# Semaphore waits of the hand-synchronised conditional-projection and attention kernel: shared wait helpers replaced by direct waits on every engine queue

A Trainium2 kernel in raw Bass, reviewed for correctness before it was run.

## The reference

~~~python
import numpy as np
import jax
import jax.numpy as jnp
def _softmax(x, axis=-1):
    return jax.nn.softmax(x, axis=axis)
def _gelu(x):
    return jax.nn.gelu(x, approximate=True)
def _silu(x):
    return jax.nn.silu(x)
def _sigmoid(x):
    return jax.nn.sigmoid(x)
def _layernorm(x, axis=-1, eps=1e-05):
    m = jnp.mean(x, axis=axis, keepdims=True)
    v = jnp.var(x, axis=axis, keepdims=True)
    return (x - m) / jnp.sqrt(v + eps)
def _scatter_add(tgt, idx, src, axis=0):
    return tgt.at[idx].add(src)
def _segment_sum(src, seg, n):
    return jax.ops.segment_sum(src, seg, n)
kernel_name = 'mk_cond_resid_d2_seqx_r4_7fd898'
def setup_inputs(seed: int=0):
    np.random.seed(seed)
    _w = jnp.asarray
    def _rec_inputs():
        import jax
        import jax.numpy as jnp
        _rk = jax.random.key(seed)
        x = -7.109e-05 + 0.9999 * jax.random.normal(jax.random.fold_in(_rk, 1), (64, 64, 512), jnp.float32)
        _lenS = 64 - jax.random.randint(jax.random.fold_in(_rk, 7), (64,), 0, max(1, 64 // 4) + 1, jnp.int32)
        _lenS2 = 64 - jax.random.randint(jax.random.fold_in(_rk, 8), (64,), 0, max(1, 64 // 4) + 1, jnp.int32)
        itok_B_1_198 = jax.random.randint(jax.random.fold_in(_rk, 11), (64,), 1, 199, jnp.int32)
        cond_1 = jax.random.uniform(jax.random.fold_in(_rk, 12), (64, 1), jnp.float32, 0.0, 1.37214)
        return (x, itok_B_1_198, cond_1)
    x, itok_B_1_198, cond_1 = _rec_inputs()
    def _L0_cond_setup():
        import jax, jax.numpy as jnp
        import numpy as np
        B, C, T = (128, 64, 512)
        S, D = (200, 64)
        key = jax.random.key(seed)
        k1, k2, k3 = jax.random.split(key, 3)
        x = jax.random.normal(k1, (B, C, T), dtype=jnp.float32)
        conditions = jax.random.randint(k2, (B,), 0, S, dtype=jnp.int64)
        weights = jax.random.normal(k3, (S, C, D), dtype=jnp.float32) / jnp.sqrt(jnp.float32(C))
        return {'x': x, 'conditions': conditions, 'weights': weights}
    _L0_cond_all = _L0_cond_setup()
    _L0_cond_in = {k: v for k, v in _L0_cond_all.items() if k in ('weights',)}
    del _L0_cond_all
    def _L1_cond_setup():
        import jax, jax.numpy as jnp
        import numpy as np
        B, S, D_MODEL, NHEAD = (4, 512, 512, 16)
        HEAD_DIM = D_MODEL // NHEAD
        key = jax.random.key(seed)
        ks = jax.random.split(key, 6)
        scale = 1.0 / np.sqrt(D_MODEL)
        return {'hidden_states': jax.random.normal(ks[0], (B, S, D_MODEL), dtype=jnp.float32), 'attention_precision': jax.random.uniform(ks[1], (B, 1, 1), dtype=jnp.float32, minval=0.5, maxval=2.0), 'Wq': jax.random.normal(ks[2], (D_MODEL, D_MODEL), dtype=jnp.float32) * scale, 'Wk': jax.random.normal(ks[3], (D_MODEL, D_MODEL), dtype=jnp.float32) * scale, 'Wv': jax.random.normal(ks[4], (D_MODEL, D_MODEL), dtype=jnp.float32) * scale, 'Wo': jax.random.normal(ks[5], (D_MODEL, D_MODEL), dtype=jnp.float32) * scale}
    _L1_cond_all = _L1_cond_setup()
    _L1_cond_in = {k: v for k, v in _L1_cond_all.items() if k in ('Wq', 'Wk', 'Wv', 'Wo')}
    del _L1_cond_all
    return {'x': x, 'itok_B_1_198': itok_B_1_198, 'cond_1': cond_1, 'L0_cond_weights': _L0_cond_in['weights'], 'L1_cond_Wq': _L1_cond_in['Wq'], 'L1_cond_Wk': _L1_cond_in['Wk'], 'L1_cond_Wv': _L1_cond_in['Wv'], 'L1_cond_Wo': _L1_cond_in['Wo']}
def reference(x, itok_B_1_198, cond_1, L0_cond_weights, L1_cond_Wq, L1_cond_Wk, L1_cond_Wv, L1_cond_Wo):
    import jax
    import jax.numpy as jnp
    def _L0_cond_ref(x, conditions, weights):
        import jax, jax.numpy as jnp
        import numpy as np
        B, C, T = (128, 64, 512)
        S, D = (200, 64)
        w = weights[conditions]
        return jnp.einsum('bct,bcd->bdt', x, w)
    def _L1_cond_ref(hidden_states, attention_precision, Wq, Wk, Wv, Wo):
        import jax, jax.numpy as jnp
        import numpy as np
        B, S, D_MODEL, NHEAD = (4, 512, 512, 16)
        HEAD_DIM = D_MODEL // NHEAD
        b, s, _ = hidden_states.shape
        def proj(x, W):
            y = jnp.einsum('bsd,ed->bse', x, W)
            return y.reshape(b, s, NHEAD, HEAD_DIM).transpose(0, 2, 1, 3)
        q = proj(hidden_states, Wq)
        k = proj(hidden_states, Wk)
        v = proj(hidden_states, Wv)
        beta = jnp.minimum(attention_precision, 4.0)[:, None]
        q = q * beta
        scores = jnp.einsum('bhqd,bhkd->bhqk', q, k) / np.sqrt(HEAD_DIM)
        causal = jnp.tril(jnp.ones((s, s), dtype=bool))
        scores = jnp.where(causal, scores, jnp.finfo(scores.dtype).min)
        attn = jax.nn.softmax(scores, axis=-1)
        out = jnp.einsum('bhqk,bhkd->bhqd', attn, v)
        out = out.transpose(0, 2, 1, 3).reshape(b, s, D_MODEL)
        return jnp.einsum('bsd,ed->bse', out, Wo)
    x = x + _L0_cond_ref(x, itok_B_1_198, L0_cond_weights)
    x = x + _L1_cond_ref(x, cond_1[:, None, :], L1_cond_Wq, L1_cond_Wk, L1_cond_Wv, L1_cond_Wo)
    return x
_drawn_inputs = setup_inputs
def setup_inputs(seed=0):
    import zlib
    import numpy as np
    out = dict(_drawn_inputs(seed))
    spreads = {}
    factors = {}
    for name, (base, spread) in spreads.items():
        noise = np.random.default_rng([zlib.crc32(name.encode()), seed]).standard_normal(out[name].shape)
        drawn = base * np.exp(spread * noise) if base else spread * noise
        out[name] = jnp.asarray(drawn.astype(out[name].dtype))
    for name, factor in factors.items():
        out[name] = (out[name] * factor).astype(out[name].dtype)
    return out
~~~

## The kernel before

This version passed the check below.

~~~python
from contextlib import ExitStack
import concourse.bass as bass
from concourse import mybir
P = 128
F32 = mybir.dt.float32
F32R = mybir.dt.float32r
I32 = mybir.dt.int32
ALU = mybir.AluOpType
ACT = mybir.ActivationFunctionType
AX_X = mybir.AxisListType.X
MASKED = -3.0e38
BETA_MAX = 4.0
def cond_attention_kernel(nc, x, cond_index, precision, cond_w, wq, wk, wv, wo, out):
    B, S, D = x.shape
    NCOND = cond_w.shape[0]
    HD = 32
    HALF = P // 2
    C = D // P
    R = P // HD
    PAIRS = 4
    GB = 2 * PAIRS
    TOK = GB * S
    G = B // GB
    SLOTS = R * GB // 2
    INV_SQRT = float(HD) ** -0.5
    assert S == HALF and TOK == 512 and D == 512 and G >= 3
    PROLOGUE = ([f"wq{j}" for j in range(C)] + [f"wk{j}" for j in range(C)] + [f"l{p}" for p in range(PAIRS)]
                + [f"t{p}" for p in range(PAIRS)] + [f"wv{j}" for j in range(C)] + [f"wo{j}" for j in range(C)])
    TAIL = ["o0", "o1", "l0", "o2", "l1", "t0", "o3", "P0", "l2", "t1", "A0", "l3", "t2", "P1", "t3", "A1"]
    STEADY = ["q0", "k0", "q1", "k1", "q2", "k2", "q3", "k3", "v0", "v1", "v2", "v3"] + [s for s in TAIL if s[0] in "olt"]
    FIRST = [f for f in STEADY if f[0] != "o"]
    LAST = [f for f in STEADY if f[0] not in "lt"]
    EPILOGUE = [f"o{p}" for p in range(PAIRS)]
    class Section:
        def __init__(self, fills, base, g, first=False, last=False):
            self.at = {f: n for n, f in enumerate(fills)}
            self.base, self.g, self.first, self.last = base, g, first, last
        def bank(self, f):
            return self.at[f] % 2
        def before(self, f):
            return self.base + self.at[f] // 2
    n_pro, n_first, n_steady = len(PROLOGUE) // 2, len(FIRST) // 2, len(STEADY) // 2
    n_last = len(LAST) // 2
    prologue = Section(PROLOGUE, 0, None)
    section_first = Section(FIRST, n_pro, 0, first=True)
    def steady(g):
        return Section(STEADY, g * n_steady + (n_pro + n_first - n_steady), g)
    section_last = Section(LAST, (G - 1) * n_steady + (n_pro + n_first - n_steady), G - 1, last=True)
    epilogue = Section(EPILOGUE, section_last.base + n_last, G)
    x_v = x.rearrange("(g p b) s d -> g (b s) p d", p=PAIRS, b=2)
    out_v = out.rearrange("(g p b) s d -> g p (b s) d", p=PAIRS, b=2)
    idx_v = cond_index.rearrange("(o b) -> o b", o=1)
    w_chunks = {k: w.rearrange("(c p) d -> p c d", p=P) for k, w in (("wq", wq), ("wk", wk), ("wv", wv), ("wo", wo))}
    WEIGHTS = ("wq", "wk", "wv", "wo")
    with ExitStack() as ctx:
        def sb(name, shape, dt=F32):
            return ctx.enter_context(nc.sbuf_tensor(name, shape, dt))
        def psum(name, shape):
            return ctx.enter_context(nc.psum_tensor(name, shape, F32))
        def sem(name):
            return ctx.enter_context(nc.semaphore(name))
        x_sb = sb("x_sb", [P, PAIRS, D])
        x1 = sb("x1", [P, PAIRS, D])
        xres = sb("xres", [P, PAIRS, D])
        y = sb("y", [P, PAIRS, D])
        x1T_h = sb("x1T_h", [P, C, TOK], F32R)
        x1T_l = sb("x1T_l", [P, C, TOK], F32R)
        wT_h = {k: sb(k + "T_h", [P, C, D], F32R) for k in WEIGHTS}
        wT_l = {k: sb(k + "T_l", [P, C, D], F32R) for k in WEIGHTS}
        QT = sb("QT", [P, C, TOK])
        KT = sb("KT", [P, C, TOK])
        V = sb("V", [P, PAIRS, D])
        prob = sb("prob", [P, C, SLOTS, S])
        probT = sb("probT", [P, R // 2, 2, PAIRS // 2, 2, S])
        attnT_h = sb("attnT_h", [P, C, TOK], F32R)
        attnT_l = sb("attnT_l", [P, C, TOK], F32R)
        wblk = sb("wblk", [P, PAIRS, P])
        ident = sb("ident", [P, P])
        tri = sb("tri", [P, P])
        mask = sb("mask", [P, S])
        idx = sb("idx", [1, B], I32)
        beta = sb("beta", [P, B])
        rowmax = sb("rowmax", [P, C, SLOTS])
        rowsum = sb("rowsum", [P, C, SLOTS])
        rowinv = sb("rowinv", [P, C, SLOTS])
        raw = {"wq": prob[:, 0:2].rearrange("p a s k -> p (a s k)").rearrange("p (c d) -> p c d", c=C),
               "wk": prob[:, 2:4].rearrange("p a s k -> p (a s k)").rearrange("p (c d) -> p c d", c=C),
               "wv": y[:, :, :], "wo": xres[:, :, :]}
        work = psum("work", [P, 2, 512])
        score = psum("score", [P, 2, 512])
        pT = psum("pT", [P, 2, 512])
        av = psum("av", [P, 2, 512])
        full = [sem(f"full{b}") for b in range(2)]
        emptied = [sem(f"emptied{b}") for b in range(2)]
        high_done = sem("high_done")
        raw_loaded = {k: sem(k + "_loaded") for k in ("wq", "wk", "wo")}
        idx_loaded = sem("idx_loaded")
        beta_loaded = sem("beta_loaded")
        x_loaded = sem("x_loaded")
        w_loaded = sem("w_loaded")
        beta_ready = sem("beta_ready")
        ident_zero = sem("ident_zero")
        ident_ready = sem("ident_ready")
        tri_zero = sem("tri_zero")
        tri_ready = sem("tri_ready")
        wblk_zero = sem("wblk_zero")
        mask_ready = sem("mask_ready")
        kept = sem("kept")
        scored = sem("scored")
        masked = sem("masked")
        maxed = sem("maxed")
        shifted = sem("shifted")
        exped = sem("exped")
        summed = sem("summed")
        inverted = sem("inverted")
        normed = sem("normed")
        pT_full = sem("pT_full")
        pT_copied = sem("pT_copied")
        y_moved = sem("y_moved")
        raw_loaded["wv"] = y_moved
        attending = sem("attending")
        av_full = sem("av_full")
        attn_high = sem("attn_high")
        attn_done = sem("attn_done")
        block = ctx.enter_context(nc.Block())
        def wait(eng, s, value):
            if isinstance(value, int) and value <= 0:
                return
            eng.wait_ge(s, value)
        def wait_full(eng, sec, f):
            wait(eng, full[sec.bank(f)], sec.before(f) + 1)
        def wait_emptied(eng, sec, f):
            wait(eng, emptied[sec.bank(f)], sec.before(f) + 1)
        @block.sync
        def _(sp):
            def load_group(g, n):
                sp.dma_start(x_sb[:, :, :], x_v[bass.ds(g, 1)].rearrange("o q p d -> (o q) p d")
                             ).then_inc(x_loaded, 16)
                for b in range(GB):
                    p, b2 = b // 2, b % 2
                    s = sp.value_load(idx[0:1, bass.ds(g * GB + b, 1)], min_val=0, max_val=NCOND - 1)
                    sp.dma_start(wblk[b2 * HALF:(b2 + 1) * HALF, p, b2 * HALF:(b2 + 1) * HALF],
                                 cond_w[bass.ds(s, 1)].rearrange("o c d -> (o c) d")).then_inc(w_loaded, 16)
            def store_group(sec, g):
                for p in range(PAIRS):
                    wait_emptied(sp, sec, f"o{p}")
                    sp.dma_start(out_v[bass.ds(g, 1), p].rearrange("o q d -> (o q) d"), y[:, p, :]
                                 ).then_inc(y_moved, 16)
            sp.dma_start(idx[:, :], idx_v).then_inc(idx_loaded, 16)
            sp.wait_ge(idx_loaded, 16)
            sp.wait_ge(wblk_zero, 1)
            load_group(0, 0)
            def section(sec, previous_l3):
                g = sec.g
                if not sec.last:
                    wait_emptied(sp, previous_l3, "l3")
                    load_group(g + 1, g + 1)
                if not sec.first:
                    store_group(sec, g - 1)
            section(section_first, prologue)
            wait_emptied(sp, section_first, "l3")
            load_group(2, 2)
            store_group(steady(1), 0)
            with sp.Fori(2, G - 1) as g:
                section(steady(g), steady(g - 1))
            section(section_last, None)
            store_group(epilogue, G - 1)
            sp.wait_ge(y_moved, 16 + 16 * PAIRS * G)
        @block.gpsimd
        def _(pool):
            nc.gpsimd.memset(wblk[:, :, :], 0.0).then_inc(wblk_zero, 1)
            nc.gpsimd.memset(ident[:, :], 0.0).then_inc(ident_zero, 1)
            pool.wait_ge(ident_zero, 1)
            nc.gpsimd.affine_select(out=ident[:, :], in_=ident[:, :], compare_op=ALU.not_equal, fill=1.0, base=0,
                                    pattern=[[-1, P]], channel_multiplier=1).then_inc(ident_ready, 1)
            nc.gpsimd.memset(tri[:, :], 0.0).then_inc(tri_zero, 1)
            pool.wait_ge(tri_zero, 1)
            nc.gpsimd.affine_select(out=tri[:, :], in_=tri[:, :], compare_op=ALU.is_ge, fill=MASKED, base=0,
                                    pattern=[[-1, P]], channel_multiplier=1).then_inc(tri_ready, 1)
            def broadcast(t, c):
                return t[:, c, :].unsqueeze(2).to_broadcast([P, SLOTS, S])
            def shift(g, c):
                wait(pool, maxed, g * C + c + 1)
                nc.gpsimd.tensor_tensor(prob[:, c], prob[:, c], broadcast(rowmax, c), ALU.subtract
                                        ).then_inc(shifted, 1)
            def normalise(g, c):
                wait(pool, inverted, g * C + c + 1)
                nc.gpsimd.tensor_tensor(prob[:, c], prob[:, c], broadcast(rowinv, c), ALU.mult
                                        ).then_inc(normed, 1)
            def section(sec):
                for c in range(C):
                    shift(sec.g, c)
                    normalise(sec.g, c)
            section(section_first)
            with pool.Fori(1, G - 1) as g:
                section(steady(g))
            section(section_last)
        @block.scalar
        def _(act):
            act.dma_start(raw["wq"], w_chunks["wq"]).then_inc(raw_loaded["wq"], 16)
            act.dma_start(raw["wk"], w_chunks["wk"]).then_inc(raw_loaded["wk"], 16)
            act.dma_start(beta[:, :], precision.rearrange("b o -> o b").to_broadcast([P, B])).then_inc(beta_loaded, 16)
            act.dma_start(raw["wv"], w_chunks["wv"]).then_inc(raw_loaded["wv"], 16)
            act.dma_start(raw["wo"], w_chunks["wo"]).then_inc(raw_loaded["wo"], 16)
            def copy(o, i):
                return nc.scalar.activation(o, i, ACT.Copy)
            def weight_high(k, j):
                f = f"{k}{j}"
                wait_full(act, prologue, f)
                copy(wT_h[k][:, j, :], work[:, prologue.bank(f), :]).then_inc(high_done, 1)
            def x1T_high(sec, p):
                f = f"t{p}"
                wait_full(act, sec, f)
                copy(x1T_h[:, :, p * P:(p + 1) * P],
                     work[:, sec.bank(f), :].rearrange("q (c t) -> q c t", c=C)).then_inc(high_done, 1)
            def empty_to(sec, f, dst):
                wait_full(act, sec, f)
                copy(dst, work[:, sec.bank(f), :]).then_inc(emptied[sec.bank(f)], 1)
            def k_copy(sec, c):
                empty_to(sec, f"k{c}", KT[:, c, :])
            def v_copy(sec, p):
                empty_to(sec, f"v{p}", V[:, p, :])
            def exp(g, c):
                wait(act, shifted, g * C + c + 1)
                nc.scalar.activation(prob[:, c], prob[:, c], ACT.Exp, scale=INV_SQRT).then_inc(exped, 1)
            def pT_copy(g, c):
                wait(act, pT_full, g * C + c + 1)
                copy(probT[:].rearrange("q a b c d e -> q (a b c d e)"), pT[:].rearrange("q a b -> q (a b)")
                     ).then_inc(pT_copied, 1)
            def attn_hi(g, c):
                wait(act, av_full, g * C + c + 1)
                copy(attnT_h[:, c, :].rearrange("q (p b s) -> q b p s", p=PAIRS, b=2),
                     av[:, :, 0:TOK // 2].rearrange("q b (p s) -> q b p s", p=PAIRS)).then_inc(attn_high, 1)
            def keep(sec, p):
                if not sec.first:
                    wait_emptied(act, sec, f"o{p}")
                elif p == 0:
                    for f in ("l3", "l2", f"wo{C - 1}", f"wo{C - 2}"):
                        wait_emptied(act, prologue, f)
                copy(xres[:, p, :], x1[:, p, :]).then_inc(kept, 1)
            def section(sec):
                g = sec.g
                if not sec.first:
                    pT_copy(g - 1, 2)
                k_copy(sec, 0)
                if not sec.first:
                    attn_hi(g - 1, 2)
                    pT_copy(g - 1, 3)
                k_copy(sec, 1)
                exp(g, 0)
                if not sec.first:
                    attn_hi(g - 1, 3)
                k_copy(sec, 2)
                exp(g, 1)
                k_copy(sec, 3)
                v_copy(sec, 0)
                exp(g, 2)
                v_copy(sec, 1)
                v_copy(sec, 2)
                exp(g, 3)
                v_copy(sec, 3)
                for kind, n in TAIL:
                    n = int(n)
                    if kind == "o":
                        keep(sec, n)
                    if kind == "t" and not sec.last:
                        x1T_high(sec, n)
                    if kind == "P":
                        pT_copy(g, n)
                    if kind == "A":
                        attn_hi(g, n)
            for j in range(C):
                weight_high("wq", j)
            for j in range(C):
                weight_high("wk", j)
            for p in range(PAIRS):
                x1T_high(prologue, p)
            for j in range(C):
                weight_high("wv", j)
            for j in range(C):
                weight_high("wo", j)
            section(section_first)
            with act.Fori(1, G - 1) as g:
                section(steady(g))
            section(section_last)
            for c in (2, 3):
                pT_copy(G - 1, c)
                attn_hi(G - 1, c)
        @block.vector
        def _(dve):
            high_per_group = PAIRS
            high_weights = 4 * C
            def weight_low(k, j):
                f = f"{k}{j}"
                n = {"wq": 0, "wk": C, "wv": 2 * C + PAIRS, "wo": 3 * C + PAIRS}[k] + j
                wait(dve, high_done, n + 1)
                nc.vector.tensor_tensor(wT_l[k][:, j, :], work[:, prologue.bank(f), :],
                                        wT_h[k][:, j, :].bitcast(F32), ALU.subtract
                                        ).then_inc(emptied[prologue.bank(f)], 1)
            def x1_add(sec, p):
                f = f"l{p}"
                if sec is prologue:
                    wait(dve, x_loaded, 16)
                else:
                    wait(dve, kept, sec.g * PAIRS + p + 1)
                wait_full(dve, sec, f)
                nc.vector.tensor_tensor(x1[:, p, :], work[:, sec.bank(f), :], x_sb[:, p, :], ALU.add
                                        ).then_inc(emptied[sec.bank(f)], 1)
            def x1T_low(sec, p, g_next):
                f = f"t{p}"
                n = 2 * C + p if sec is prologue else g_next * high_per_group + high_weights + p
                wait(dve, high_done, n + 1)
                nc.vector.tensor_tensor(x1T_l[:, :, p * P:(p + 1) * P],
                                        work[:, sec.bank(f), :].rearrange("q (c t) -> q c t", c=C),
                                        x1T_h[:, :, p * P:(p + 1) * P].bitcast(F32), ALU.subtract
                                        ).then_inc(emptied[sec.bank(f)], 1)
            def q_scale(sec, c):
                f = f"q{c}"
                wait_full(dve, sec, f)
                nc.vector.tensor_tensor(QT[:, c, :].rearrange("q (b s) -> q b s", b=GB),
                                        work[:, sec.bank(f), :].rearrange("q (b s) -> q b s", b=GB),
                                        beta[:, bass.ds(sec.g * GB, GB)].unsqueeze(2).to_broadcast([P, GB, S]),
                                        ALU.mult).then_inc(emptied[sec.bank(f)], 1)
            def mask_scores(g, c):
                wait(dve, scored, (g * C + c) * 2 + 2)
                nc.vector.tensor_tensor(prob[:, c], score[:].rearrange("q a (n k) -> q (a n) k", k=S),
                                        mask[:, :].unsqueeze(1).to_broadcast([P, SLOTS, S]), ALU.add
                                        ).then_inc(masked, 1)
            def max_rows(g, c):
                wait(dve, masked, g * C + c + 1)
                nc.vector.reduce_max(rowmax[:, c, :], prob[:, c], AX_X).then_inc(maxed, 1)
            def sum_rows(g, c):
                wait(dve, exped, g * C + c + 1)
                nc.vector.reduce_sum(rowsum[:, c, :], prob[:, c], AX_X).then_inc(summed, 1)
                wait(dve, summed, g * C + c + 1)
                nc.vector.reciprocal(rowinv[:, c, :], rowsum[:, c, :]).then_inc(inverted, 1)
            def attn_lo(g, c):
                wait(dve, attn_high, g * C + c + 1)
                nc.vector.tensor_tensor(attnT_l[:, c, :].rearrange("q (p b s) -> q b p s", p=PAIRS, b=2),
                                        av[:, :, 0:TOK // 2].rearrange("q b (p s) -> q b p s", p=PAIRS),
                                        attnT_h[:, c, :].bitcast(F32).rearrange("q (p b s) -> q b p s",
                                                                                p=PAIRS, b=2),
                                        ALU.subtract).then_inc(attn_done, 1)
            def residual(sec, p):
                f = f"o{p}"
                if p == 0:
                    wait(dve, y_moved, (sec.g - 1) * 16 * PAIRS + 16)
                wait_full(dve, sec, f)
                nc.vector.tensor_tensor(y[:, p, :], work[:, sec.bank(f), :], xres[:, p, :], ALU.add
                                        ).then_inc(emptied[sec.bank(f)], 1)
            def section(sec):
                g = sec.g
                q_scale(sec, 0)
                if not sec.first:
                    attn_lo(g - 1, 2)
                q_scale(sec, 1)
                mask_scores(g, 0)
                max_rows(g, 0)
                if not sec.first:
                    attn_lo(g - 1, 3)
                sum_rows(g, 0)
                q_scale(sec, 2)
                mask_scores(g, 1)
                max_rows(g, 1)
                q_scale(sec, 3)
                sum_rows(g, 1)
                mask_scores(g, 2)
                max_rows(g, 2)
                sum_rows(g, 2)
                mask_scores(g, 3)
                max_rows(g, 3)
                sum_rows(g, 3)
                for kind, n in TAIL:
                    n = int(n)
                    if kind == "o" and not sec.first:
                        residual(sec, n)
                    if kind == "l" and not sec.last:
                        x1_add(sec, n)
                    if kind == "t" and not sec.last:
                        x1T_low(sec, n, g + 1)
                    if kind == "A":
                        attn_lo(g, n)
            dve.wait_ge(tri_ready, 1)
            nc.vector.tensor_copy(mask[0:HALF, :], tri[0:HALF, 0:HALF]).then_inc(mask_ready, 1)
            nc.vector.tensor_copy(mask[HALF:P, :], tri[HALF:P, HALF:P]).then_inc(mask_ready, 1)
            dve.wait_ge(beta_loaded, 16)
            nc.vector.tensor_scalar(beta[:, :], beta[:, :], BETA_MAX, None, ALU.min).then_inc(beta_ready, 1)
            for j in range(C):
                weight_low("wq", j)
            for j in range(C):
                weight_low("wk", j)
            for p in range(PAIRS):
                x1_add(prologue, p)
            for p in range(PAIRS):
                x1T_low(prologue, p, 0)
            for j in range(C):
                weight_low("wv", j)
            for j in range(C):
                weight_low("wo", j)
            dve.wait_ge(mask_ready, 2)
            dve.wait_ge(beta_ready, 1)
            section(section_first)
            with dve.Fori(1, G - 1) as g:
                section(steady(g))
            section(section_last)
            for c in (2, 3):
                attn_lo(G - 1, c)
            for p in range(PAIRS):
                residual(epilogue, p)
        @block.tensor
        def _(pe):
            def start_fill(sec, f):
                wait(pe, emptied[sec.bank(f)], sec.before(f))
                return work[:, sec.bank(f), :]
            def transpose_weight(k, j):
                f = f"{k}{j}"
                if j == 0:
                    pe.wait_ge(raw_loaded[k], 16)
                bank = start_fill(prologue, f)
                for c in range(C):
                    last = nc.tensor.transpose(bank[:, c * P:(c + 1) * P], raw[k][:, c, j * P:(j + 1) * P], ident[:, :])
                last.then_inc(full[prologue.bank(f)], 1)
            def first_layer(sec, p, g_next):
                f = f"l{p}"
                if p == 0:
                    wait(pe, x_loaded, (g_next + 1) * 16)
                    wait(pe, w_loaded, (g_next + 1) * (16 * GB))
                bank = start_fill(sec, f)
                nc.tensor.matmul(bank, wblk[:, p, :], x_sb[:, p, :], start=True, stop=True
                                 ).then_inc(full[sec.bank(f)], 1)
            def transpose_x1(sec, p):
                f = f"t{p}"
                bank = start_fill(sec, f)
                wait_emptied(pe, sec, f"l{p}")
                for c in range(C):
                    last = nc.tensor.transpose(bank[:, c * P:(c + 1) * P], x1[:, p, c * P:(c + 1) * P], ident[:, :])
                last.then_inc(full[sec.bank(f)], 1)
            def product(sec, f, left, right):
                bank = start_fill(sec, f)
                n = 0
                for c in range(C):
                    for a, b in ((1, 0), (0, 1), (0, 0)):
                        last = nc.tensor.matmul(bank, left[a](c), right[b](c), start=(n == 0), stop=(n == 3 * C - 1))
                        n += 1
                last.then_inc(full[sec.bank(f)], 1)
            def project_T(sec, kind, c):
                if kind == "q" and c == 0:
                    for b in range(2):
                        wait(pe, emptied[b], sec.base)
                k = "w" + kind
                product(sec, f"{kind}{c}", [lambda j: wT_h[k][:, j, c * P:(c + 1) * P],
                                            lambda j: wT_l[k][:, j, c * P:(c + 1) * P]],
                        [lambda j: x1T_h[:, j, :], lambda j: x1T_l[:, j, :]])
            def project_v(sec, p):
                product(sec, f"v{p}", [lambda j: x1T_h[:, j, p * P:(p + 1) * P],
                                       lambda j: x1T_l[:, j, p * P:(p + 1) * P]],
                        [lambda j: wT_h["wv"][:, j, :], lambda j: wT_l["wv"][:, j, :]])
            def project_out(sec, p):
                if p == 0:
                    wait(pe, attn_done, sec.g * C)
                product(sec, f"o{p}", [lambda j: attnT_h[:, j, p * P:(p + 1) * P],
                                       lambda j: attnT_l[:, j, p * P:(p + 1) * P]],
                        [lambda j: wT_h["wo"][:, j, :], lambda j: wT_l["wo"][:, j, :]])
            def scores(sec, c, i):
                if i == 0:
                    for kind in "qk":
                        wait_emptied(pe, sec, f"{kind}{c}")
                    wait(pe, masked, sec.g * C + c)
                else:
                    wait(pe, scored, (sec.g * C + c) * 2 + 1)
                for p in range(PAIRS):
                    for b2 in range(2):
                        for j in range(2):
                            r, b, x2 = 2 * j + i, 2 * p + b2, p % 2
                            slot = (i * 2 + p // 2) * 2 + b2
                            last = nc.tensor.matmul(
                                score[x2 * HALF:(x2 + 1) * HALF, j, slot * S:(slot + 1) * S],
                                QT[r * HD:(r + 1) * HD, c, b * S:(b + 1) * S],
                                KT[r * HD:(r + 1) * HD, c, b * S:(b + 1) * S], start=True, stop=True)
                last.then_inc(scored, 1)
            def transpose_prob(g, c):
                wait(pe, normed, g * C + c + 1)
                wait(pe, pT_copied, g * C + c)
                for n in range(SLOTS // 2):
                    last = nc.tensor.transpose(pT[:, n // 4, (n % 4) * P:(n % 4 + 1) * P],
                                               prob[:, c, 2 * n:2 * n + 2, :].rearrange("q a k -> q (a k)"),
                                               ident[:, :])
                last.then_inc(pT_full, 1)
            def attend(g, c):
                wait(pe, attn_done, g * C + c)
                pe.wait_ge(pT_copied, g * C + c + 1).then_inc(attending, 1)
                for p in range(PAIRS):
                    for r in range(R):
                        for b2 in range(2):
                            h = c * R + r
                            last = nc.tensor.matmul(
                                av[r * HD:(r + 1) * HD, b2, p * S:(p + 1) * S],
                                V[b2 * HALF:(b2 + 1) * HALF, p, h * HD:(h + 1) * HD],
                                probT[b2 * HALF:(b2 + 1) * HALF, r // 2, r % 2, p // 2, p % 2, :],
                                start=True, stop=True)
                last.then_inc(av_full, 1)
            def section(sec):
                g = sec.g
                project_T(sec, "q", 0)
                if not sec.first:
                    transpose_prob(g - 1, 2)
                project_T(sec, "k", 0)
                if not sec.first:
                    attend(g - 1, 2)
                scores(sec, 0, 0)
                project_T(sec, "q", 1)
                scores(sec, 0, 1)
                if not sec.first:
                    transpose_prob(g - 1, 3)
                project_T(sec, "k", 1)
                if not sec.first:
                    attend(g - 1, 3)
                scores(sec, 1, 0)
                project_T(sec, "q", 2)
                scores(sec, 1, 1)
                project_T(sec, "k", 2)
                project_T(sec, "q", 3)
                scores(sec, 2, 0)
                project_T(sec, "k", 3)
                scores(sec, 2, 1)
                project_v(sec, 0)
                scores(sec, 3, 0)
                project_v(sec, 1)
                scores(sec, 3, 1)
                project_v(sec, 2)
                project_v(sec, 3)
                for kind, n in TAIL:
                    n = int(n)
                    if kind == "o" and not sec.first:
                        project_out(sec, n)
                    if kind == "l" and not sec.last:
                        first_layer(sec, n, g + 1)
                    if kind == "t" and not sec.last:
                        transpose_x1(sec, n)
                    if kind == "P":
                        transpose_prob(g, n)
                    if kind == "A":
                        if n == 0:
                            wait_emptied(pe, sec, "v2")
                            wait_emptied(pe, sec, "v3")
                        attend(g, n)
            pe.wait_ge(ident_ready, 1)
            for k in ("wq", "wk"):
                for j in range(C):
                    transpose_weight(k, j)
            for p in range(PAIRS):
                first_layer(prologue, p, 0)
            for p in range(PAIRS):
                transpose_x1(prologue, p)
            for k in ("wv", "wo"):
                for j in range(C):
                    transpose_weight(k, j)
            section(section_first)
            with pe.Fori(1, G - 1) as g:
                section(steady(g))
            section(section_last)
            for c in (2, 3):
                transpose_prob(G - 1, c)
                attend(G - 1, c)
            for p in range(PAIRS):
                project_out(epilogue, p)
_INS = ["x", "itok_B_1_198", "cond_1", "L0_cond_weights", "L1_cond_Wq", "L1_cond_Wk", "L1_cond_Wv", "L1_cond_Wo"]
def kernel(**inputs):
    import numpy as _np
    import concourse.bacc as _bacc
    from concourse import mybir as _mybir
    from concourse.bass_utils import run_bass_kernel_spmd as _run
    nc = _bacc.Bacc("TRN2", target_bir_lowering=False, num_devices=1)
    arrays, args = {}, []
    for name in _INS:
        a = _np.ascontiguousarray(inputs[name])
        arrays[f"in_{name}_dram"] = a
        args.append(nc.dram_tensor(f"in_{name}_dram", a.shape, _mybir.dt.from_np(a.dtype), kind="ExternalInput").ap())
    shape = _np.shape(inputs["x"])
    args.append(nc.dram_tensor("out_0_dram", shape, _mybir.dt.float32, kind="ExternalOutput").ap())
    cond_attention_kernel(nc, *args)
    r = _run(nc, [arrays], core_ids=[0])
    return r.results[0]["out_0_dram"]
~~~

## The change

The change removes the closures `wait`, `wait_full` and `wait_emptied` and has each engine issue `wait_ge` itself. A new `Section.filled(f)` names the count a work-bank semaphore has reached once fill `f` is finished. The old helper silently dropped waits for constant zero; the few places where that applied now carry their own condition. The instruction streams, buffers and schedule are meant to stay as they were.

~~~diff
--- before.py
+++ after.py
@@ -38,8 +38,10 @@
         def bank(self, f):
             return self.at[f] % 2
         def before(self, f):
             return self.base + self.at[f] // 2
+        def filled(self, f):
+            return self.before(f) + 1
     n_pro, n_first, n_steady = len(PROLOGUE) // 2, len(FIRST) // 2, len(STEADY) // 2
     n_last = len(LAST) // 2
     prologue = Section(PROLOGUE, 0, None)
     section_first = Section(FIRST, n_pro, 0, first=True)
@@ -122,16 +124,8 @@
         av_full = sem("av_full")
         attn_high = sem("attn_high")
         attn_done = sem("attn_done")
         block = ctx.enter_context(nc.Block())
-        def wait(eng, s, value):
-            if isinstance(value, int) and value <= 0:
-                return
-            eng.wait_ge(s, value)
-        def wait_full(eng, sec, f):
-            wait(eng, full[sec.bank(f)], sec.before(f) + 1)
-        def wait_emptied(eng, sec, f):
-            wait(eng, emptied[sec.bank(f)], sec.before(f) + 1)
         @block.sync
         def _(sp):
             def load_group(g, n):
                 sp.dma_start(x_sb[:, :, :], x_v[bass.ds(g, 1)].rearrange("o q p d -> (o q) p d")
@@ -142,9 +136,9 @@
                     sp.dma_start(wblk[b2 * HALF:(b2 + 1) * HALF, p, b2 * HALF:(b2 + 1) * HALF],
                                  cond_w[bass.ds(s, 1)].rearrange("o c d -> (o c) d")).then_inc(w_loaded, 16)
             def store_group(sec, g):
                 for p in range(PAIRS):
-                    wait_emptied(sp, sec, f"o{p}")
+                    sp.wait_ge(emptied[sec.bank(f"o{p}")], sec.filled(f"o{p}"))
                     sp.dma_start(out_v[bass.ds(g, 1), p].rearrange("o q d -> (o q) d"), y[:, p, :]
                                  ).then_inc(y_moved, 16)
             sp.dma_start(idx[:, :], idx_v).then_inc(idx_loaded, 16)
             sp.wait_ge(idx_loaded, 16)
@@ -152,14 +146,14 @@
             load_group(0, 0)
             def section(sec, previous_l3):
                 g = sec.g
                 if not sec.last:
-                    wait_emptied(sp, previous_l3, "l3")
+                    sp.wait_ge(emptied[previous_l3.bank("l3")], previous_l3.filled("l3"))
                     load_group(g + 1, g + 1)
                 if not sec.first:
                     store_group(sec, g - 1)
             section(section_first, prologue)
-            wait_emptied(sp, section_first, "l3")
+            sp.wait_ge(emptied[section_first.bank("l3")], section_first.filled("l3"))
             load_group(2, 2)
             store_group(steady(1), 0)
             with sp.Fori(2, G - 1) as g:
                 section(steady(g), steady(g - 1))
@@ -179,13 +173,13 @@
                                     pattern=[[-1, P]], channel_multiplier=1).then_inc(tri_ready, 1)
             def broadcast(t, c):
                 return t[:, c, :].unsqueeze(2).to_broadcast([P, SLOTS, S])
             def shift(g, c):
-                wait(pool, maxed, g * C + c + 1)
+                pool.wait_ge(maxed, g * C + c + 1)
                 nc.gpsimd.tensor_tensor(prob[:, c], prob[:, c], broadcast(rowmax, c), ALU.subtract
                                         ).then_inc(shifted, 1)
             def normalise(g, c):
-                wait(pool, inverted, g * C + c + 1)
+                pool.wait_ge(inverted, g * C + c + 1)
                 nc.gpsimd.tensor_tensor(prob[:, c], prob[:, c], broadcast(rowinv, c), ALU.mult
                                         ).then_inc(normed, 1)
             def section(sec):
                 for c in range(C):
@@ -205,39 +199,39 @@
             def copy(o, i):
                 return nc.scalar.activation(o, i, ACT.Copy)
             def weight_high(k, j):
                 f = f"{k}{j}"
-                wait_full(act, prologue, f)
+                act.wait_ge(full[prologue.bank(f)], prologue.filled(f))
                 copy(wT_h[k][:, j, :], work[:, prologue.bank(f), :]).then_inc(high_done, 1)
             def x1T_high(sec, p):
                 f = f"t{p}"
-                wait_full(act, sec, f)
+                act.wait_ge(full[sec.bank(f)], sec.filled(f))
                 copy(x1T_h[:, :, p * P:(p + 1) * P],
                      work[:, sec.bank(f), :].rearrange("q (c t) -> q c t", c=C)).then_inc(high_done, 1)
             def empty_to(sec, f, dst):
-                wait_full(act, sec, f)
+                act.wait_ge(full[sec.bank(f)], sec.filled(f))
                 copy(dst, work[:, sec.bank(f), :]).then_inc(emptied[sec.bank(f)], 1)
             def k_copy(sec, c):
                 empty_to(sec, f"k{c}", KT[:, c, :])
             def v_copy(sec, p):
                 empty_to(sec, f"v{p}", V[:, p, :])
             def exp(g, c):
-                wait(act, shifted, g * C + c + 1)
+                act.wait_ge(shifted, g * C + c + 1)
                 nc.scalar.activation(prob[:, c], prob[:, c], ACT.Exp, scale=INV_SQRT).then_inc(exped, 1)
             def pT_copy(g, c):
-                wait(act, pT_full, g * C + c + 1)
+                act.wait_ge(pT_full, g * C + c + 1)
                 copy(probT[:].rearrange("q a b c d e -> q (a b c d e)"), pT[:].rearrange("q a b -> q (a b)")
                      ).then_inc(pT_copied, 1)
             def attn_hi(g, c):
-                wait(act, av_full, g * C + c + 1)
+                act.wait_ge(av_full, g * C + c + 1)
                 copy(attnT_h[:, c, :].rearrange("q (p b s) -> q b p s", p=PAIRS, b=2),
                      av[:, :, 0:TOK // 2].rearrange("q b (p s) -> q b p s", p=PAIRS)).then_inc(attn_high, 1)
             def keep(sec, p):
                 if not sec.first:
-                    wait_emptied(act, sec, f"o{p}")
+                    act.wait_ge(emptied[sec.bank(f"o{p}")], sec.filled(f"o{p}"))
                 elif p == 0:
                     for f in ("l3", "l2", f"wo{C - 1}", f"wo{C - 2}"):
-                        wait_emptied(act, prologue, f)
+                        act.wait_ge(emptied[prologue.bank(f)], prologue.filled(f))
                 copy(xres[:, p, :], x1[:, p, :]).then_inc(kept, 1)
             def section(sec):
                 g = sec.g
                 if not sec.first:
@@ -292,61 +286,61 @@
             high_weights = 4 * C
             def weight_low(k, j):
                 f = f"{k}{j}"
                 n = {"wq": 0, "wk": C, "wv": 2 * C + PAIRS, "wo": 3 * C + PAIRS}[k] + j
-                wait(dve, high_done, n + 1)
+                dve.wait_ge(high_done, n + 1)
                 nc.vector.tensor_tensor(wT_l[k][:, j, :], work[:, prologue.bank(f), :],
                                         wT_h[k][:, j, :].bitcast(F32), ALU.subtract
                                         ).then_inc(emptied[prologue.bank(f)], 1)
             def x1_add(sec, p):
                 f = f"l{p}"
                 if sec is prologue:
-                    wait(dve, x_loaded, 16)
+                    dve.wait_ge(x_loaded, 16)
                 else:
-                    wait(dve, kept, sec.g * PAIRS + p + 1)
-                wait_full(dve, sec, f)
+                    dve.wait_ge(kept, sec.g * PAIRS + p + 1)
+                dve.wait_ge(full[sec.bank(f)], sec.filled(f))
                 nc.vector.tensor_tensor(x1[:, p, :], work[:, sec.bank(f), :], x_sb[:, p, :], ALU.add
                                         ).then_inc(emptied[sec.bank(f)], 1)
             def x1T_low(sec, p, g_next):
                 f = f"t{p}"
                 n = 2 * C + p if sec is prologue else g_next * high_per_group + high_weights + p
-                wait(dve, high_done, n + 1)
+                dve.wait_ge(high_done, n + 1)
                 nc.vector.tensor_tensor(x1T_l[:, :, p * P:(p + 1) * P],
                                         work[:, sec.bank(f), :].rearrange("q (c t) -> q c t", c=C),
                                         x1T_h[:, :, p * P:(p + 1) * P].bitcast(F32), ALU.subtract
                                         ).then_inc(emptied[sec.bank(f)], 1)
             def q_scale(sec, c):
                 f = f"q{c}"
-                wait_full(dve, sec, f)
+                dve.wait_ge(full[sec.bank(f)], sec.filled(f))
                 nc.vector.tensor_tensor(QT[:, c, :].rearrange("q (b s) -> q b s", b=GB),
                                         work[:, sec.bank(f), :].rearrange("q (b s) -> q b s", b=GB),
                                         beta[:, bass.ds(sec.g * GB, GB)].unsqueeze(2).to_broadcast([P, GB, S]),
                                         ALU.mult).then_inc(emptied[sec.bank(f)], 1)
             def mask_scores(g, c):
-                wait(dve, scored, (g * C + c) * 2 + 2)
+                dve.wait_ge(scored, (g * C + c) * 2 + 2)
                 nc.vector.tensor_tensor(prob[:, c], score[:].rearrange("q a (n k) -> q (a n) k", k=S),
                                         mask[:, :].unsqueeze(1).to_broadcast([P, SLOTS, S]), ALU.add
                                         ).then_inc(masked, 1)
             def max_rows(g, c):
-                wait(dve, masked, g * C + c + 1)
+                dve.wait_ge(masked, g * C + c + 1)
                 nc.vector.reduce_max(rowmax[:, c, :], prob[:, c], AX_X).then_inc(maxed, 1)
             def sum_rows(g, c):
-                wait(dve, exped, g * C + c + 1)
+                dve.wait_ge(exped, g * C + c + 1)
                 nc.vector.reduce_sum(rowsum[:, c, :], prob[:, c], AX_X).then_inc(summed, 1)
-                wait(dve, summed, g * C + c + 1)
+                dve.wait_ge(summed, g * C + c + 1)
                 nc.vector.reciprocal(rowinv[:, c, :], rowsum[:, c, :]).then_inc(inverted, 1)
             def attn_lo(g, c):
-                wait(dve, attn_high, g * C + c + 1)
+                dve.wait_ge(attn_high, g * C + c + 1)
                 nc.vector.tensor_tensor(attnT_l[:, c, :].rearrange("q (p b s) -> q b p s", p=PAIRS, b=2),
                                         av[:, :, 0:TOK // 2].rearrange("q b (p s) -> q b p s", p=PAIRS),
                                         attnT_h[:, c, :].bitcast(F32).rearrange("q (p b s) -> q b p s",
                                                                                 p=PAIRS, b=2),
                                         ALU.subtract).then_inc(attn_done, 1)
             def residual(sec, p):
                 f = f"o{p}"
                 if p == 0:
-                    wait(dve, y_moved, (sec.g - 1) * 16 * PAIRS + 16)
-                wait_full(dve, sec, f)
+                    dve.wait_ge(y_moved, (sec.g - 1) * 16 * PAIRS + 16)
+                dve.wait_ge(full[sec.bank(f)], sec.filled(f))
                 nc.vector.tensor_tensor(y[:, p, :], work[:, sec.bank(f), :], xres[:, p, :], ALU.add
                                         ).then_inc(emptied[sec.bank(f)], 1)
             def section(sec):
                 g = sec.g
@@ -409,9 +403,10 @@
                 residual(epilogue, p)
         @block.tensor
         def _(pe):
             def start_fill(sec, f):
-                wait(pe, emptied[sec.bank(f)], sec.before(f))
+                if sec is not prologue or sec.before(f) > 0:
+                    pe.wait_ge(emptied[sec.bank(f)], sec.before(f))
                 return work[:, sec.bank(f), :]
             def transpose_weight(k, j):
                 f = f"{k}{j}"
                 if j == 0:
@@ -422,17 +417,17 @@
                 last.then_inc(full[prologue.bank(f)], 1)
             def first_layer(sec, p, g_next):
                 f = f"l{p}"
                 if p == 0:
-                    wait(pe, x_loaded, (g_next + 1) * 16)
-                    wait(pe, w_loaded, (g_next + 1) * (16 * GB))
+                    pe.wait_ge(x_loaded, (g_next + 1) * 16)
+                    pe.wait_ge(w_loaded, (g_next + 1) * (16 * GB))
                 bank = start_fill(sec, f)
                 nc.tensor.matmul(bank, wblk[:, p, :], x_sb[:, p, :], start=True, stop=True
                                  ).then_inc(full[sec.bank(f)], 1)
             def transpose_x1(sec, p):
                 f = f"t{p}"
                 bank = start_fill(sec, f)
-                wait_emptied(pe, sec, f"l{p}")
+                pe.wait_ge(emptied[sec.bank(f"l{p}")], sec.filled(f"l{p}"))
                 for c in range(C):
                     last = nc.tensor.transpose(bank[:, c * P:(c + 1) * P], x1[:, p, c * P:(c + 1) * P], ident[:, :])
                 last.then_inc(full[sec.bank(f)], 1)
             def product(sec, f, left, right):
@@ -445,9 +440,9 @@
                 last.then_inc(full[sec.bank(f)], 1)
             def project_T(sec, kind, c):
                 if kind == "q" and c == 0:
                     for b in range(2):
-                        wait(pe, emptied[b], sec.base)
+                        pe.wait_ge(emptied[b], sec.base)
                 k = "w" + kind
                 product(sec, f"{kind}{c}", [lambda j: wT_h[k][:, j, c * P:(c + 1) * P],
                                             lambda j: wT_l[k][:, j, c * P:(c + 1) * P]],
                         [lambda j: x1T_h[:, j, :], lambda j: x1T_l[:, j, :]])
@@ -456,19 +451,20 @@
                                        lambda j: x1T_l[:, j, p * P:(p + 1) * P]],
                         [lambda j: wT_h["wv"][:, j, :], lambda j: wT_l["wv"][:, j, :]])
             def project_out(sec, p):
                 if p == 0:
-                    wait(pe, attn_done, sec.g * C)
+                    pe.wait_ge(attn_done, sec.g * C)
                 product(sec, f"o{p}", [lambda j: attnT_h[:, j, p * P:(p + 1) * P],
                                        lambda j: attnT_l[:, j, p * P:(p + 1) * P]],
                         [lambda j: wT_h["wo"][:, j, :], lambda j: wT_l["wo"][:, j, :]])
             def scores(sec, c, i):
                 if i == 0:
                     for kind in "qk":
-                        wait_emptied(pe, sec, f"{kind}{c}")
-                    wait(pe, masked, sec.g * C + c)
+                        pe.wait_ge(emptied[sec.bank(f"{kind}{c}")], sec.filled(f"{kind}{c}"))
+                    if not (sec.first and c == 0):
+                        pe.wait_ge(masked, sec.g * C + c)
                 else:
-                    wait(pe, scored, (sec.g * C + c) * 2 + 1)
+                    pe.wait_ge(scored, (sec.g * C + c) * 2 + 1)
                 for p in range(PAIRS):
                     for b2 in range(2):
                         for j in range(2):
                             r, b, x2 = 2 * j + i, 2 * p + b2, p % 2
@@ -478,17 +474,19 @@
                                 QT[r * HD:(r + 1) * HD, c, b * S:(b + 1) * S],
                                 KT[r * HD:(r + 1) * HD, c, b * S:(b + 1) * S], start=True, stop=True)
                 last.then_inc(scored, 1)
             def transpose_prob(g, c):
-                wait(pe, normed, g * C + c + 1)
-                wait(pe, pT_copied, g * C + c)
+                pe.wait_ge(normed, g * C + c + 1)
+                if not (isinstance(g, int) and g * C + c == 0):
+                    pe.wait_ge(pT_copied, g * C + c)
                 for n in range(SLOTS // 2):
                     last = nc.tensor.transpose(pT[:, n // 4, (n % 4) * P:(n % 4 + 1) * P],
                                                prob[:, c, 2 * n:2 * n + 2, :].rearrange("q a k -> q (a k)"),
                                                ident[:, :])
                 last.then_inc(pT_full, 1)
             def attend(g, c):
-                wait(pe, attn_done, g * C + c)
+                if not (isinstance(g, int) and g * C + c == 0):
+                    pe.wait_ge(attn_done, g * C + c)
                 pe.wait_ge(pT_copied, g * C + c + 1).then_inc(attending, 1)
                 for p in range(PAIRS):
                     for r in range(R):
                         for b2 in range(2):
@@ -540,10 +538,10 @@
                     if kind == "P":
                         transpose_prob(g, n)
                     if kind == "A":
                         if n == 0:
-                            wait_emptied(pe, sec, "v2")
-                            wait_emptied(pe, sec, "v3")
+                            pe.wait_ge(emptied[sec.bank("v2")], sec.filled("v2"))
+                            pe.wait_ge(emptied[sec.bank("v3")], sec.filled("v3"))
                         attend(g, n)
             pe.wait_ge(ident_ready, 1)
             for k in ("wq", "wk"):
                 for j in range(C):
~~~

## The check

The check is the build for the chip, then a run in the instruction-level simulator with its race detector on. The run must end, and the outputs must be finite and agree with the reference within bounds. The ways it can end:

A. it passes
B. a data race: two accesses to the same memory (SBUF, PSUM or DRAM) that nothing orders, a PSUM bank conflict among them
C. a semaphore race: a wait that different increments can meet, or an increment or clear that is not ordered with a wait and can change what the wait sees
D. deadlock or hang: instructions wait on each other for ever, whether the build finds the cycle, the simulator stops, or the run times out
E. NaN or inf turns up in an output or on the way
F. wrong values: finite, but they differ from the reference by more than the check allows
G. a read of memory that was never written or still holds another tile's data, or an access out of bounds
H. the build refuses the kernel: no space, an operand or instruction that the hardware rules do not allow, or a check of the builder such as low-precision accumulation
I. the chip stops the program with an error

## The review, before the run

The arithmetic, access patterns, buffers and increments are not in the diff. The question is whether every engine still issues the same waits with the same values. The earlier version passed, so an identical stream passes too.

**Values.** `filled(f)` returns `self.before(f) + 1`, exactly the value in `wait_full` and `wait_emptied`. Each replacement keeps its semaphore kind: `full` in `weight_high`, `x1T_high`, `empty_to`, `x1_add`, `q_scale` and `residual`; `emptied` in `store_group`, the "l3" gates, `keep`, `transpose_x1`, `scores` and the v2/v3 gate before `attend`. Semaphore and value are taken from the same section and the same fill name each time.

**Dropped waits.** The old helper skipped only a Python int that was zero or negative, so each such site needs a guard.
- `start_fill`: the prologue's first two fills, wq0 and wq1, have `before` 0. The guard `if sec is not prologue or sec.before(f) > 0` skips just those. PROLOGUE has 24 fills, so `n_pro` is 12, and later sections start at 12 (first), 12g+10 (steady), 94 (last) and 102 (epilogue).
- For a steady section the guard's `or` short-circuits, so a loop expression is never compared in Python.
- `scores`, `masked`: zero only at g=0, c=0, which `sec.first and c == 0` identifies.
- `transpose_prob`, `pT_copied`, and `attend`, `attn_done`: zero only for P0 and A0 of `section_first`, where g is the int 0. For `g - 1` of a loop variable, `isinstance` is false and the wait is issued, as before.

**Waits without a guard.** None can be zero.
- `project_T` waits on `sec.base`, at least 12.
- `project_out` runs only when `not sec.first`, so `sec.g * C` is at least 4.
- `residual` runs from g=1, where `(sec.g - 1) * 16 * PAIRS + 16` is 16.
- `first_layer` uses `g_next + 1`, and the rest end in `+ 1` or `+ 2`.

**Loop counts.** G is 8, so the compute loops cover g=1..6 between the first and last sections. STEADY has 24 fills, FIRST 20, LAST 16 and EPILOGUE 4, all even, so the `at % 2` bank choice stays aligned across sections. Section 1 starts at 22 = 12+10, and section 7 at 94 = 22+6·12. The epilogue starts at 102 = 94+8. SP treats section 1 separately and loops over 2..6.

**Names and engines.** No remaining call refers to a removed helper; SP, Pool, ACT, DVE and PE were each read through. Each closure waits on its own block's engine handle. `prologue` is in the enclosing scope and `x1_add` already compares against it.

**Orderings that must survive.**
- `work` banks: PE writes, ACT or DVE evacuates, and `start_fill` waits on `emptied` before reuse.
- `prob[:, c]` is overwritten by `mask_scores` after `scored`; those matmuls follow `transpose_prob(g-1, c)` in PE order.
- `pT` is reused after `pT_copied`, and `probT` is rewritten after `pT_full` of the next transpose, which follows the earlier `attend` on PE.
- `av` is reused after `attn_done`, and `score` after `masked`.
- `y` is reused after `y_moved`: at section g the wait covers the wv load (16) and g-1 stored groups of 64. The last store reaches 528, the final SP wait.
- `wblk` and `x_sb` are reloaded after "l3" is emptied. No `then_inc` was moved, including the one on `attending`.

**Numerics and build.** The float32r high/low split, the mask constant, the exponent scale, shapes and allocations are unchanged.

The least trusted place is the three `int` guards on PE. One that was too wide would let `score`, `pT` or `av` be overwritten early. Each removes only the zero-valued wait at the first use of its buffer, where there is nothing to protect.

Chances: A 96%, B 1%, C 0.5%, D 1%, E 0.2%, F 0.4%, G 0.2%, H 0.5%, I 0.2%.
Forecast: A

## The result

The version passed the check.

## Why

The increments, buffers and access patterns are not in the diff. The version before passed the check, so this one holds if every engine issues the same waits with the same values. A reading of the diff shows that it does, and the pass agrees.

**The count.** `filled` returns `self.before(f) + 1`, the value that `wait_full` and `wait_emptied` computed. Each call site takes the bank and the count from one section and one fill name, for example `sp.wait_ge(emptied[previous_l3.bank("l3")], previous_l3.filled("l3"))`. Had `filled` returned `before(f)`, each evacuation that waits on `full` would have waited for one fill too few, and ACT or DVE could have read a `work` bank that PE was still writing.

**The dropped waits.** The old helper skipped a Python int of zero or less. The sites that could yield one each have a guard.
- `start_fill`: among the 24 prologue fills only wq0 and wq1 have `before` 0. The guard `if sec is not prologue or sec.before(f) > 0` skips those two. Testing only `sec is not prologue` would have dropped the waits of the other 22, so wq2 could overwrite bank 0 while wq0 was still being evacuated.
- `scores`: `if not (sec.first and c == 0)` drops only the value 0. This guard has little slack. With `sec.first` alone, the first section would lose the waits for c = 1 to 3. `scores(sec, 1, 0)` would then wait only on q1 and k1. On DVE `q_scale(sec, 1)` stands before `mask_scores(g, 0)`, so PE could overwrite `score` while DVE still read it.
- `attend` and `transpose_prob`: g is the int 0 and c is 0 only at A0 and P0 of the first section. At `g - 1` inside a loop g is not an int, so the wait is issued as before.

One of these waits is covered twice. PE alternates `transpose_prob` and `attend`, and `attend` for c waits for `pT_copied` at `g * C + c + 1`. That is the value the next `transpose_prob` asks for, so a wider guard there would leave `pT` ordered.

**No other zero.** `sec.base` is at least 12. `project_out` starts at section 1 with `attn_done` at 4. `residual` starts with `y_moved` at 16. `x1_add` waits for the constant 16 on `x_loaded` in the prologue. The remaining values end in `+ 1` or `+ 2`, or use `g_next + 1`.

**Loop arithmetic.** With G = 8 the bases are 12 for the first section, 12g + 10 for the steady ones, 94 for the last and 102 for the epilogue. Every list of fills is even in length (24, 20, 24, 16, 4), so `at % 2` keeps the banks alternating across sections. The `or` in `start_fill` short-circuits for loop sections, so a loop expression is never compared in Python there.

**What is not settled.** The pass confirms the whole kernel and not each equivalence by itself. No instruction streams of the two versions are shown side by side. The slips described above were not run, and nothing shown tells what the builder or race detector does with a wait for 0.

## On a chip

Nothing shown is a run on a chip. The simulator pass does not settle whether the real engines stay off one PSUM bank and quadrant at the same time; the Trainium skill's "PSUM — Partial Sum Buffer" page says the chip does not arbitrate such a collision, and that the run then completes with an error status and can return wrong data. By the code, semaphores order each hand-over of `work`, `score`, `pT` and `av` between engines.

## The review in hindsight

The forecast was right. The deciding step was to treat the change as a rewrite of waits only: show that `filled` equals the old `before + 1`, then find every site where the old helper could have skipped a zero and match it with a guard. The list of unguarded waits closed the other half of that question, though it left out the constant 16 on `x_loaded` in `x1_add`.

The closing paragraph is loose. It speaks of "three `int` guards on PE", but only two test `isinstance`; `scores` tests `sec.first`, and `start_fill` has a fourth guard of another form.

It also says a guard that was too wide would let `score`, `pT` or `av` be overwritten early. For `pT` that does not hold, because `attend` on PE already waits for the count that the next `transpose_prob` needs. For `score` it does hold, since `q_scale(sec, 1)` precedes `mask_scores(g, 0)` on DVE. The code order of PE and DVE would have told the two apart. Neither slip touches the forecast.

## What to carry to other kernels

When a shared wait helper is written out inline, compare the waits issued and not the text: the semaphore, the section and the value at each site. List the cases the helper skipped in silence, and check that each new guard skips exactly those, for Python ints and loop variables alike. For each guard, look whether another wait on the same engine already covers the buffer; where none does, as with `masked` for `score`, a guard one case too wide leaves the reuse unordered.
